# Vector-engine totals for the third token group of each routed-expert piece, with their semaphore bookkeeping

A Trainium2 kernel in raw Bass, reviewed for correctness before it was run.

## The reference

~~~python
import numpy as np
import jax
import jax.numpy as jnp
def _softmax(x, axis=-1):
    return jax.nn.softmax(x, axis=axis)
def _gelu(x):
    return jax.nn.gelu(x, approximate=True)
def _silu(x):
    return jax.nn.silu(x)
def _sigmoid(x):
    return jax.nn.sigmoid(x)
def _layernorm(x, axis=-1, eps=1e-05):
    m = jnp.mean(x, axis=axis, keepdims=True)
    v = jnp.var(x, axis=axis, keepdims=True)
    return (x - m) / jnp.sqrt(v + eps)
def _scatter_add(tgt, idx, src, axis=0):
    return tgt.at[idx].add(src)
def _segment_sum(src, seg, n):
    return jax.ops.segment_sum(src, seg, n)
kernel_name = 'mk_recurrent_d1_jaxref_r2_116360'
def setup_inputs(seed: int=0):
    np.random.seed(seed)
    _w = jnp.asarray
    def _L0_attn_setup():
        import jax, jax.numpy as jnp
        import numpy as np
        def log_g(x):
            return jnp.where(x >= 0, jnp.log(jax.nn.relu(x) + 0.5), -jax.nn.softplus(-x))
        def _reference_tuple_inner(x, W1, b1, W2, b2, init_h):
            B, S, _ = x.shape
            Din = init_h.shape[0]
            proj = x @ W1 + b1
            hidden, forget_gate, input_gate = jnp.split(proj, 3, axis=-1)
            diff = jax.nn.softplus(-forget_gate) - jax.nn.softplus(-input_gate)
            log_coeffs = -jax.nn.softplus(diff)
            log_val_coeffs = -jax.nn.softplus(-diff)
            log_values = log_val_coeffs + log_g(hidden)
            prev_log_hidden = jnp.broadcast_to(log_g(init_h), (B, 1, Din))
            log_values = jnp.concatenate([prev_log_hidden, log_values], axis=1)
            log_coeffs = jnp.pad(log_coeffs, ((0, 0), (1, 0), (0, 0)))
            a_star = jnp.cumsum(log_coeffs, axis=1)
            log_h = a_star + jax.lax.cumlogsumexp(log_values - a_star, axis=1)
            out_h = jnp.exp(log_h[:, -S:])
            next_hidden = out_h[:, -1:]
            next_log_hidden = log_h[:, -1:]
            out = out_h @ W2 + b2
            return (out, next_hidden, next_log_hidden)
        key = jax.random.key(seed)
        ks = jax.random.split(key, 6)
        B, S, D, Din = (4, 2048, 512, 1024)
        x = jax.random.normal(ks[0], (B, S, D), jnp.float32)
        s1 = 1.0 / np.sqrt(D)
        W1 = jax.random.normal(ks[1], (D, 3 * Din), jnp.float32) * s1
        b1 = jax.random.normal(ks[2], (3 * Din,), jnp.float32) * s1
        b1 = b1.at[Din:2 * Din].add(1.0)
        s2 = 1.0 / np.sqrt(Din)
        W2 = jax.random.normal(ks[3], (Din, D), jnp.float32) * s2
        b2 = jax.random.normal(ks[4], (D,), jnp.float32) * s2
        init_h = jax.random.normal(ks[5], (Din,), jnp.float32)
        return {'x': x, 'W1': W1, 'b1': b1, 'W2': W2, 'b2': b2, 'init_h': init_h}
    _L0_attn_in = _L0_attn_setup()
    def _L0_ffn_setup():
        import jax, jax.numpy as jnp
        import numpy as np
        H = 512
        I = 1024
        E = 32
        B, S = (4, 1024)
        def _grouped_mm(a, w, group_sizes):
            return jax.lax.ragged_dot(a, w, group_sizes)
        def _swiglu(x, gw, uw, dw):
            return jax.nn.silu(x @ gw) * (x @ uw) @ dw
        key = jax.random.key(seed)
        ks = jax.random.split(key, 8)
        scale = 0.02
        inp = {'hidden_states': jax.random.normal(ks[0], (B, S, H), dtype=jnp.float32), 'gate_w': jax.random.normal(ks[1], (H, E), dtype=jnp.float32) * scale, 'shared_gate_w': jax.random.normal(ks[2], (H, I), dtype=jnp.float32) * scale, 'shared_up_w': jax.random.normal(ks[3], (H, I), dtype=jnp.float32) * scale, 'shared_down_w': jax.random.normal(ks[4], (I, H), dtype=jnp.float32) * scale, 'routed_gate_w': jax.random.normal(ks[5], (E, H, I), dtype=jnp.float32) * scale, 'routed_up_w': jax.random.normal(ks[6], (E, H, I), dtype=jnp.float32) * scale, 'routed_down_w': jax.random.normal(ks[7], (E, I, H), dtype=jnp.float32) * scale}
        return inp
    _L0_ffn_in = _L0_ffn_setup()
    _d = {'L0_attn_x': _L0_attn_in['x'], 'L0_attn_W1': _L0_attn_in['W1'], 'L0_attn_b1': _L0_attn_in['b1'], 'L0_attn_W2': _L0_attn_in['W2'], 'L0_attn_b2': _L0_attn_in['b2'], 'L0_attn_init_h': _L0_attn_in['init_h'], 'L0_ffn_gate_w': _L0_ffn_in['gate_w'], 'L0_ffn_shared_gate_w': _L0_ffn_in['shared_gate_w'], 'L0_ffn_shared_up_w': _L0_ffn_in['shared_up_w'], 'L0_ffn_shared_down_w': _L0_ffn_in['shared_down_w'], 'L0_ffn_routed_gate_w': _L0_ffn_in['routed_gate_w'], 'L0_ffn_routed_up_w': _L0_ffn_in['routed_up_w'], 'L0_ffn_routed_down_w': _L0_ffn_in['routed_down_w']}
    _x0 = _d['L0_attn_x']
    _d['L0_attn_x'] = jax.random.normal(jax.random.fold_in(jax.random.key(seed), 1), (8, 1024, 512), dtype=_x0.dtype)
    del _x0
    return _d
def reference(L0_attn_x, L0_attn_W1, L0_attn_b1, L0_attn_W2, L0_attn_b2, L0_attn_init_h, L0_ffn_gate_w, L0_ffn_shared_gate_w, L0_ffn_shared_up_w, L0_ffn_shared_down_w, L0_ffn_routed_gate_w, L0_ffn_routed_up_w, L0_ffn_routed_down_w):
    def _L0_attn_ref(x, W1, b1, W2, b2, init_h):
        import jax, jax.numpy as jnp
        import numpy as np
        def log_g(x):
            return jnp.where(x >= 0, jnp.log(jax.nn.relu(x) + 0.5), -jax.nn.softplus(-x))
        def _reference_tuple_inner(x, W1, b1, W2, b2, init_h):
            B, S, _ = x.shape
            Din = init_h.shape[0]
            proj = x @ W1 + b1
            hidden, forget_gate, input_gate = jnp.split(proj, 3, axis=-1)
            diff = jax.nn.softplus(-forget_gate) - jax.nn.softplus(-input_gate)
            log_coeffs = -jax.nn.softplus(diff)
            log_val_coeffs = -jax.nn.softplus(-diff)
            log_values = log_val_coeffs + log_g(hidden)
            prev_log_hidden = jnp.broadcast_to(log_g(init_h), (B, 1, Din))
            log_values = jnp.concatenate([prev_log_hidden, log_values], axis=1)
            log_coeffs = jnp.pad(log_coeffs, ((0, 0), (1, 0), (0, 0)))
            a_star = jnp.cumsum(log_coeffs, axis=1)
            log_h = a_star + jax.lax.cumlogsumexp(log_values - a_star, axis=1)
            out_h = jnp.exp(log_h[:, -S:])
            next_hidden = out_h[:, -1:]
            next_log_hidden = log_h[:, -1:]
            out = out_h @ W2 + b2
            return (out, next_hidden, next_log_hidden)
        return _reference_tuple_inner(x, W1, b1, W2, b2, init_h)[0]
    def _L0_ffn_ref(hidden_states, gate_w, shared_gate_w, shared_up_w, shared_down_w, routed_gate_w, routed_up_w, routed_down_w):
        import jax, jax.numpy as jnp
        import numpy as np
        H = 512
        I = 1024
        E = 32
        B, S = (4, 1024)
        def _grouped_mm(a, w, group_sizes):
            return jax.lax.ragged_dot(a, w, group_sizes)
        def _swiglu(x, gw, uw, dw):
            return jax.nn.silu(x @ gw) * (x @ uw) @ dw
        b, s, h = hidden_states.shape
        x = hidden_states.reshape(-1, h)
        shared_out = _swiglu(x, shared_gate_w, shared_up_w, shared_down_w)
        logits = x @ gate_w
        topk_ids = jnp.argmax(logits, axis=-1)
        topk_val = jnp.max(logits, axis=-1)
        scores = jax.nn.sigmoid(topk_val)[:, None]
        xs = x * scores
        tokens_per_expert = jnp.zeros((E,), jnp.int32).at[topk_ids].add(1)
        order = jnp.argsort(topk_ids)
        sorted_x = xs[order]
        g = _grouped_mm(sorted_x, routed_gate_w, tokens_per_expert)
        u = _grouped_mm(sorted_x, routed_up_w, tokens_per_expert)
        d = _grouped_mm(jax.nn.silu(g) * u, routed_down_w, tokens_per_expert)
        inv = jnp.argsort(order)
        routed_out = d[inv]
        return (shared_out + routed_out).reshape(b, s, h)
    x = L0_attn_x
    xn = _layernorm(x, axis=-1)
    s = _L0_attn_ref(xn, L0_attn_W1, L0_attn_b1, L0_attn_W2, L0_attn_b2, L0_attn_init_h)
    g = _silu(_L0_ffn_ref(xn, L0_ffn_gate_w, L0_ffn_shared_gate_w, L0_ffn_shared_up_w, L0_ffn_shared_down_w, L0_ffn_routed_gate_w, L0_ffn_routed_up_w, L0_ffn_routed_down_w))
    x = x + s * g
    return x
_drawn_inputs = setup_inputs
def setup_inputs(seed=0):
    import zlib
    import numpy as np
    out = dict(_drawn_inputs(seed))
    spreads = {}
    factors = {'L0_attn_W1': 4.117,
     'L0_attn_b1': 8.0,
     'L0_attn_b2': 8.0,
     'L0_attn_init_h': 8.0,
     'L0_ffn_gate_w': 3.762,
     'L0_ffn_routed_gate_w': 3.751,
     'L0_ffn_routed_up_w': 3.713,
     'L0_ffn_routed_down_w': 3.707,
     'L0_ffn_shared_gate_w': 3.348,
     'L0_ffn_shared_up_w': 3.277,
     'L0_ffn_shared_down_w': 3.277}
    for name, (base, spread) in spreads.items():
        noise = np.random.default_rng([zlib.crc32(name.encode()), seed]).standard_normal(out[name].shape)
        drawn = base * np.exp(spread * noise) if base else spread * noise
        out[name] = jnp.asarray(drawn.astype(out[name].dtype))
    for name, factor in factors.items():
        out[name] = (out[name] * factor).astype(out[name].dtype)
    return out
~~~

## The kernel before

This version failed with a data race:

~~~text
RaceCondition: Single-core race (core 0)
READ(yo2_4355) without proper synchronization with prior op WRITE(yo2_4355) which is DVE instruction #2142, but this READ is only synchronized with DVE instructions through #2140.
Prior Instruction I-9852 : DVE TensorTensor wait:S[yo_free]>=R[DVE_tmp_9787] out=[dt.float32@yo2_4355_set:[[512, 64], [1, 512]]] in=[dt.float32@bank7_set:[[512, 64], [1, 512]], dt.float32@shared_and_s2_4359_set:[[1024, 64], [1, 512]]] op=AluOpType.add  update:S[half_summed]++1
Current Instruction I-9853 : DVE TensorTensor out=[dt.float32@yo2_4355_set:[[512, 64], [1, 512]]] in=[dt.float32@bank7_set+32768:[[512, 64], [1, 512]], dt.float32@yo2_4355_set:[[512, 64], [1, 512]]] op=AluOpType.add  update:S[z_done2]++1
~~~

Parts that the change does not touch are left out, as marked.

~~~python
from contextlib import ExitStack
import concourse.bass as bass
from concourse import mybir
ALU = mybir.AluOpType
ACT = mybir.ActivationFunctionType
F32 = mybir.dt.float32
F32R = mybir.dt.float32r
BF16 = mybir.dt.bfloat16
I32 = mybir.dt.int32
U32 = mybir.dt.uint32
AX_X = mybir.AxisListType.X
P = 128
CHUNK = 512
TILES = CHUNK // P
EPS = 1e-5
UNIT = 32
PIECE = 384
SIZES = (8, 10, 12)
class Shapes:
    def __init__(self, x, W1, gate_w, sgw):
        self.B, self.S, self.D = x.shape
        self.T = self.B * self.S
# ... lines 23 to 29 left out
        self.NT = self.T // P
        self.NU = self.T // UNIT + self.E * SIZES[0]
        self.MOST = (self.T - 1) // PIECE
        self.ROWS = self.NU * UNIT // P + 1
class Kit:
# ... lines 35 to 41 left out
    def sb(self, name, shape, dt=F32):
        return self.ctx.enter_context(self.nc.sbuf_tensor(name, shape, dt))
    def ps(self, name, shape, dt=F32):
        return self.ctx.enter_context(self.nc.psum_tensor(name, shape, dt))
    def sem(self, name):
        self.sems.append(self.nc.alloc_semaphore(name))
        return self.sems[-1]
def settle(eng, settled):
    eng.sem_inc(settled, 1)
def matmul_pairs(pe, out, w, x, start, stop):
    pe.matmul(out, w[0], x[0], start=start, stop=False)
# ... lines 53 to 58 left out
def at_least(eng, sem, value):
    if not isinstance(value, int) or value > 0:
        eng.wait_ge(sem, value)
FIRST_PIECE, FIRST_UNIT, FIRST_THIRD, FULL, LAST = range(5)
def shared_sweep(nc, z, x, gate_w, sgw, suw, sdw, xT, xT_dram, xs_dram, ss_dram, onehot, ident, tok_dram,
                 slot, token, plan, b1, b1s, init_h, i0):
    NT, T = z.NT, z.T
    N = NT * z.E
    KD, NI, E, D, I, NCH = z.KD, z.NI, z.E, z.D, z.I, z.NCH
# ... lines 68 to 70 left out
    with ExitStack() as ctx:
# ... lines 72 to 75 left out
        QC = I // TILES
# ... lines 77 to 79 left out
        HALF = TILES // 2
# ... lines 81 to 114 left out
        TB = CHUNK // E
        pieces = [(t, min(t + TB, NT)) for t in range(0, NT, TB)]
        assert len(pieces) <= 4 and N <= TILES * D
        flat = lambda a: a.rearrange("p q d -> p (q d)")[:, 0:N]
        tot = flat(x_in[:, 0]).rearrange("p (e t) -> p e t", e=E)
        incl = flat(x_in[:, 1]).rearrange("p (e t) -> p e t", e=E)
# ... lines 121 to 142 left out
        def turned(c, q):
            if isinstance(c, int) and c == 0 and q > 0:
                return (psG[0], psG[1], psU[0])[q - 1][:].rearrange("p (k t) -> p k t", k=KD)
            return psT[:]
        def late(c):
            return not (isinstance(c, int) and c < 2)
        def by_quarter(row):
            return row.rearrange("p (k a i) -> p a k i", k=KD, a=KD)
# ... lines 151 to 154 left out
        def by_expert(c):
            if isinstance(c, int) and c == 0:
                return onehot[0:2 * E].rearrange("p t e -> p (t e)")[:, N - 2 * CHUNK:N].bitcast(F32)
            return h[0:2 * E, 0]
        def turned_after(c, b):
            after = (2, 3, 5, 6)
            return after.index(b) if b in after else None
        assert KD == TILES and D == KD * P and P == KD * 32
        x0_loaded = [k.sem(f"x0_loaded{q}") for q in range(TILES - 1)]
# ... lines 164 to 224 left out
        def weights(c, b, split):
            if isinstance(c, int) and c == 0:
                if b % 2 == 0 and b + 2 < NI:
                    split((0, b // 2 + 1))
# ... lines 229 to 232 left out
        def _(sp):
# ... lines 234 to 252 left out
            def one(c, j, it, more, more2):
                if more and late(c + 1):
                    quarters(c + 1, 0)
                if more2 and not (isinstance(c, int) and c == 0):
                    load(*nxt2(c, j, it))
                if more and late(c + 1):
# ... lines 259 to 344 left out
        def _(act):
# ... lines 346 to 353 left out
            def x_hi(c, j, it, q):
                if late(c):
                    act.wait_ge(quarters_turned, (c - 2) * TILES + q + 1)
                else:
                    act.wait_ge(xpose_done, c * TILES + q + 1)
                if q == 0:
# ... lines 360 to 375 left out
            def one(c, j, it, more, more2):
                for b in range(NI):
# ... lines 378 to 381 left out
                    if b >= 1:
                        h_hi(c, b - 1)
                    if more and turned_after(c, b) is not None:
                        x_hi(*nxt(c, j, it), turned_after(c, b))
                    weights(c, b, hi)
                    if b == 2 and isinstance(c, int) and c == 0:
                        scores(c, j, it)
                h_hi(c, NI - 1)
# ... lines 390 to 408 left out
        def _(dve):
# ... lines 410 to 414 left out
            def stats_of(c, j, it, q):
                if isinstance(c, int) and c == 0:
                    dve.wait_ge((x0_loaded + x_loaded[0:1])[q], 16)
                elif q == 0:
# ... lines 419 to 499 left out
            def sort(b):
# ... lines 501 to 505 left out
                elif b == 3:
                    dve.wait_ge(piece_read, len(pieces))
                    fl = lambda a: a.rearrange("p e t -> p (e t)")
                    link(dve.tensor_tensor_scan(fl(incl), fl(tot), fl(tot), 0.0, ALU.add, ALU.max))
                elif b == 4:
# ... lines 511 to 519 left out
                elif b == 5:
# ... lines 521 to 524 left out
                    link(dve.tensor_copy(plan[:, LAST], last_i[:]))
                    link(dve.tensor_scalar(plan[:, LAST], plan[:, LAST], 1.0, float(SIZES[0]), ALU.add, ALU.max))
                    for size, wanted in zip(SIZES[1:], SIZES):
                        for n in range(wanted + 1, size):
                            link(dve.scalar_tensor_tensor(plan[:, LAST], plan[:, LAST], float(n), plan[:, LAST],
                                                          ALU.is_equal, ALU.add))
# ... lines 531 to 555 left out
            def one(c, j, it, more, more2):
                for b in range(NI):
                    if not more:
                        sort(b)
                    h_mul(c, b)
                    if b >= 1:
                        h_lo(c, b - 1)
                    if b == 2 and isinstance(c, int) and c == 0:
                        route(c, j, it)
                    if more and late(c + 1) and turned_after(c, b + 1) is not None:
                        turn(*nxt(c, j, it), turned_after(c, b + 1))
                    if more and turned_after(c, b) is not None:
                        x_lo(*nxt(c, j, it), turned_after(c, b))
                    weights(c, b, lo)
                    if isinstance(c, int) and c == 0:
                        if b == 0:
                            experts_out(c, j, it)
                        elif b == 1:
                            normalise(*nxt(c, j, it))
                    if more2 and b >= NI - TILES and not (isinstance(c, int) and c == 0):
                        stats_of(*nxt2(c, j, it), b - NI + TILES)
                h_lo(c, NI - 1)
                if more2 and isinstance(c, int) and c == 0:
                    for q in range(TILES):
                        stats_of(*nxt2(c, j, it), q)
# ... lines 581 to 586 left out
                if more:
                    route(*nxt(c, j, it))
                if not more:
                    slots()
            def start(c):
# ... lines 592 to 604 left out
        def _(pe):
            pe.wait_ge(const_done, 4)
            def transposes(c, j, it, q):
                pe.wait_ge(xn_done, c * TILES + q + 1)
                if not (isinstance(c, int) and c == 0):
                    pe.wait_ge(xlo_done, c * TILES + q)
                    if q == 0:
# ... lines 612 to 630 left out
            def sort(b):
                cols = onehot[:].rearrange("p t e -> p (t e)")
                for w, b0, n0 in ((ones, 0, 0), (before, 5, len(pieces))):
                    here = range(2 * (b - b0), min(2 * (b - b0) + 2, len(pieces))) if b0 <= b < b0 + 2 else ()
                    for n in here:
                        t0, t1 = pieces[n]
# ... lines 637 to 643 left out
            def one(c, j, it, more, more2):
                first = isinstance(c, int) and c == 0
                for b in range(NI):
                    cols = slice(b * P, (b + 1) * P)
# ... lines 648 to 657 left out
                    if first and b == 1:
                        turn_logits(c, j, it)
                    if more and not late(c + 1) and turned_after(c, b) is not None:
                        transposes(*nxt(c, j, it), turned_after(c, b))
                    if not more:
                        sort(b)
                if more:
                    router(*nxt(c, j, it))
                if not more:
                    pe.wait_ge(piece_read, 2 * len(pieces))
                for q in range(TILES):
# ... lines 669 to 684 left out
def recurrence(nc, k, z, place, banks, xT, xT_dram, W1, b1s, W2, b2, i0, ss_dram, slot, token, tok_dram, plan,
               orders, listed, orders_done, lists_done):
    KD, NB, D, B, NCH = z.KD, z.NB, z.D, z.B, z.NCH
    CPS = z.S // CHUNK
    assert CPS == 2 and B >= 2
    UPS = CPS * NB
    SLOTS = UPS - 5
    ss_t = ss_dram.rearrange("(t p) d -> t p d", p=P)
    GI, GF, GH = 2, 1, 0
    SIGMOID_SET, TINY = "sigmoid_and_others", 1e-30
# ... lines 695 to 812 left out
    def scalar(act, in_last):
# ... lines 814 to 828 left out
        def body(u0, seq, first):
            act.preload_act_table_set(SIGMOID_SET)
            for n in range(UPS):
# ... lines 832 to 834 left out
                act.activation(lf[:], bank(n, 0)[:], ACT.Sigmoid, bias=bias(GF, kb)).then_inc(sf_done, 1)
                if not (first and n == 0):
                    split(U - 1)
                act.wait_ge(i_mm, U + 1)
# ... lines 839 to 850 left out
                if first and n + 2 < NB:
                    hi(n + 2)
                if isinstance(seq, int) and seq == B - 1 and n == UPS - 5:
                    in_last(act)
        body(0, 0, True)
# ... lines 856 to 859 left out
    def vector(dve, after_lists, in_last, after_last):
# ... lines 861 to 863 left out
        def scan(U, n):
# ... lines 865 to 872 left out
            dve.wait_ge(lo_done, U)
            first = start if n < NB else state
            dve.tensor_tensor_scan(hs[:], pa[:], qb[:], first[:, kb:kb + 1], ALU.mult, ALU.add)\
                .then_inc(scan_done, 1)
# ... lines 877 to 879 left out
        def output(c):
            for q in range(TILES):
                if q < TILES - 1:
                    dve.wait_ge(y_mm, c * (TILES - 1) + q + 1)
                else:
                    dve.wait_ge(out_mm, (c + 1) * NB)
                dve.wait_ge(y_stored[q], c * 16)
# ... lines 887 to 904 left out
        def begin_list():
            dve.wait_ge(rows_set, 3)
            dve.tensor_tensor(last_place[:], plan[0:1, FIRST_PIECE], plan[0:1, FULL], ALU.add)
            dve.tensor_scalar(less[:], plan[0:1, LAST], -1.0, float(SIZES[-1]), ALU.mult, ALU.add)
            dve.memset(piece_expert[:], -1.0)
            listing(dve.memset(piece_less[:], 0.0))
# ... lines 911 to 916 left out
        def end_list():
            listing(dve.tensor_scalar(piece_less[:], piece_less[:], -1.0, float(SIZES[-1]), ALU.mult, ALU.add))
            dve.tensor_copy(listed[:, 0], piece_expert[:]).then_inc(lists_done, 1)
            dve.tensor_copy(listed[:, 1], piece_less[:]).then_inc(lists_done, 1)
        begin_list()
        def body(u0, seq, first):
            for n in range(UPS):
                U, kb = u0 + n, n % NB
                lag = not (first and n == 0)
                if lag:
                    scan(U - 1, (n - 1) % UPS)
# ... lines 928 to 946 left out
                if first and n >= NB:
                    for e in range((n - NB) * z.E // NB, (n - NB + 1) * z.E // NB):
                        list_expert(e)
                    if n == UPS - 1:
                        end_list()
                        after_lists(dve)
                if isinstance(seq, int) and seq == B - 1 and n == UPS - 4:
                    in_last(dve)
        body(0, 0, True)
# ... lines 956 to 962 left out
    def tensor(pe, before_last):
# ... lines 964 to 967 left out
        def outputs(U, n, c):
            kb = n % NB
            pe.wait_ge(hi_done, U + 1)
            if isinstance(U, int) and U < NB:
                pe.wait_ge(w2_lo, U + 1)
            if kb == 0:
# ... lines 974 to 992 left out
        def body(u0, seq, first):
            for n in range(UPS):
# ... lines 995 to 997 left out
                if first and n < NB:
                    pe.wait_ge(w1_lo, n + 1)
                if not (first and n < 2):
                    pe.wait_ge(g_done, U - 1)
                gate_mm(n, 0, GF, j, f_mm)
# ... lines 1003 to 1005 left out
                gate_mm(n, 2, GH, j, h_mm)
                if not (first and n == 0):
                    outputs(U - 1, (n - 1) % UPS, seq * CPS + (n - 1) // NB)
        sequences(pe, body)
        before_last(pe)
        outputs(B * UPS - 1, UPS - 1, NCH - 1)
    UNITS = B * UPS
# ... lines 1013 to 1017 left out
def recurrent_and_routed(nc, z, base, x, xT, xT_dram, W1, b1s, W2, b2, i0, slot, token, plan,
                         rgw, ruw, rdw, xs_dram, ss_dram, tok_dram, orders, listed, ident, out):
    KD, NI, D, E, T, NU = z.KD, z.NI, z.D, z.E, z.T, z.NU
    GROUPS = PIECE // P
    STEP = P // UNIT
    NQ = NI // 2
    KH = NI // 2
    MOST = z.MOST
    LEAST, MOST_UNITS = SIZES[0], SIZES[-1]
    D0, D1 = NQ, NQ + 1
    PARTS = NQ + 2
    RING = 3
    OWN = (NQ - 1, D0, D1)
    WIDE = (GROUPS - 1) * STEP + 1
    assert SIZES[1] * UNIT == 2 * P + P // 2 and NI == 8 and PARTS == 2 * RING and NU % UNIT == 0 and NU <= D
    x_rows = x.rearrange("b s d -> (b s) d")
    out_rows = out.rearrange("b s d -> (b s) d")
    with ExitStack() as ctx:
        k = Kit(nc, ctx)
        def place(name, shape, kib, dt=F32):
            return nc.alloc_sbuf_tensor_at(name, shape, dt, offset=base + int(kib * 1024))
        banks = [k.ps(f"bank{n}", [P, 512]) for n in range(8)]
        k.sb("region", [P, (198 - 32) * 256])
# ... lines 1041 to 1062 left out
        at_out = k.sb("at_out", [P, WIDE], I32)
        by_block = lambda bank: bank[:].rearrange("p (k t) -> p k t", k=KD)
        psX = by_block(banks[0])
        psG, psU, psY = banks[1:3], banks[3:5], banks[5:8]
# ... lines 1067 to 1089 left out
        beside = k.sem("remainder_beside")
        half_summed = k.sem("half_summed")
        sg_done = k.sem("tsg_done")
        h_done = k.sem("th_done")
# ... lines 1094 to 1102 left out
        def third(eng, n, there, absent):
            if isinstance(n, int):
                return there() if n > 2 * STEP else absent()
            with eng.If(n > 2 * STEP):
                there()
            with eng.Else():
                absent()
        def by_size(eng, n, body, sizes=SIZES):
            if len(sizes) == 1:
                return body(sizes[0])
            half = len(sizes) // 2
            with eng.If(n < sizes[half]):
                by_size(eng, n, body, sizes[:half])
            with eng.Else():
                by_size(eng, n, body, sizes[half:])
        def experts(eng, piece, own):
            def expert(e, split):
                p = order(eng, FIRST_PIECE, e, 0, E + MOST)
                full = order(eng, FULL, e, 0, MOST)
                n = order(eng, LAST, e, LEAST, MOST_UNITS)
                first = isinstance(e, int) and e == 0
                with eng.If(full > 0):
                    if first:
                        for q in OWN:
                            own(q)
                    with eng.Fori(0, MOST) as i:
                        with eng.If(full > i):
                            piece(p + i, e, MOST_UNITS, False, None)
                piece(p + full, e, n, split, full if first else None)
            eng.wait_ge(orders_done, 1)
            settle(eng, settled)
# ... lines 1134 to 1142 left out
        def bank_x(p, g):
            return first_turned(g) if isinstance(p, int) and p == 0 else psX
        def raw_of(q, e):
            return first_raw[q][:] if isinstance(e, int) and e == 0 else raw[q % RING][:]
        def part(q, e):
            if q < D0:
# ... lines 1149 to 1153 left out
        def load_part(sp, q, e):
            for m, w in enumerate(part(q, e)):
                dst = pair(raw_of(q, e))[:, m] if q < D0 else raw_of(q, e)[:, 2 * m:2 * m + 2, :]
                sp.dma_start(dst, w).then_inc(raw_loaded[q], 16)
        @block.sync
        def _(sp):
# ... lines 1160 to 1180 left out
            with sp.Fori(2, E) as e:
                for q in range(PARTS):
                    if q < RING:
                        sp.wait_ge(wlo_done[q + RING], 2 * e)
                    else:
                        sp.wait_ge(wlo_done[q - RING], 2 * e + 2)
                    load_part(sp, q, e)
        HALVES = (slice(0, 2), slice(2, 4))
# ... lines 1189 to 1199 left out
        def _(pool):
# ... lines 1201 to 1235 left out
            def targets(p, u, third):
# ... lines 1237 to 1240 left out
                pool.wait_ge(at_out_done, p + 1)
                pool.sem_inc(yo_free, 1)
            def scatter(p, g, rows):
                pool.wait_ge(yo_done[g], p + 1)
# ... lines 1245 to 1248 left out
            def scatters(p, n):
                for g in range(2):
                    scatter(p, g, P)
                if isinstance(n, int):
                    return scatter(p, 2, P)
                with pool.If(n > 2 * STEP):
                    by_size(pool, n, lambda size: scatter(p, 2, size * UNIT - 2 * P), SIZES[1:])
            def landed(p):
                for g in range(GROUPS):
# ... lines 1258 to 1260 left out
            def expert(e):
# ... lines 1262 to 1264 left out
                full = order(pool, FULL, e, 0, MOST)
                n = order(pool, LAST, e, LEAST, MOST_UNITS)
                SIZE = MOST_UNITS
                with pool.If(full > 0):
# ... lines 1269 to 1281 left out
            with pool.Fori(0, E - 1) as e:
                expert(e)
            total, third, n = expert(E - 1)
            for g in range(GROUPS):
                pool.wait_ge(xg_loaded[g], (total + 1) * 16)
            for g in range(2):
                pool.wait_ge(out_stored[g], (total + 1) * 16)
            settle(pool, settled)
            with pool.If(n > 2 * STEP):
# ... lines 1291 to 1298 left out
        def _(act):
# ... lines 1300 to 1302 left out
            def own(q):
                split_hi(act, q, 0)
            recurrence_scalar(act, lambda act: own(0))
            act.sem_inc(sg_done, 2)
            for g in range(GROUPS):
                x_hi(0, g)
            for q in range(1, NQ - 1):
                own(q)
            def piece(p, e, n, split, full):
                def silu(b):
                    act.wait_ge(g_mm, p * NI + b + 1)
                    act.wait_ge(h_done, p * NI + b + 1)
                    act.activation(sg[b % 2][:], psG[b % 2][:, 0:PIECE], ACT.Silu).then_inc(sg_done, 1)
                def h_hi(b):
                    act.wait_ge(h_done, p * NI + b + 3)
                    if b < KH:
                        act.wait_ge(d0_mm, p * 2 + 2)
                    else:
                        for g in range(GROUPS):
                            act.wait_ge(y_mm[g], p + 1)
                    act.activation(hT[:, 0, b], h[b % 2][:], ACT.Copy).then_inc(hhi, 1)
                def hi(q, halves=(0, 1)):
                    if split:
                        if halves[0] == 1:
                            pass
                        elif q < D0:
                            act.wait_ge(u_mm, p * NI + 2 * q + 2)
                        elif q == D0:
                            act.wait_ge(d0_mm, p * 2 + 4)
                        else:
                            for g in range(GROUPS):
                                act.wait_ge(y_mm[g], p + 2)
                        split_hi(act, q, e + 1, halves)
                first = full is not None
                for b in range(NI):
                    silu(b)
                    if first and b == NI - 2:
                        hi(0)
                    if not first and b >= 2:
                        hi(b // 2 - 1, (b % 2,))
                    if b == NI - 1:
                        act.wait_ge(u_mm, p * NI + NI)
                        x_hi(p + 1, 0)
                    h_hi(b)
                    if first and b in (0, 2, 4):
                        own_part(act, own, OWN[b // 2], full)
                if first:
                    hi(1)
                    x_hi(p + 1, 1)
                    hi(2)
                    x_hi(p + 1, 2)
                    hi(NQ - 1)
                else:
                    hi(NQ - 1, (0,))
                    x_hi(p + 1, 1)
                    hi(NQ - 1, (1,))
                    x_hi(p + 1, 2)
                hi(D0)
                def gated(g):
                    act.wait_ge(z_done[g], p + 2)
                    act.activation(yo[g][:], yo[g][:], ACT.Silu).then_inc(zs_done[g], 1)
                gated(0)
                gated(1)
                third(act, n, lambda: gated(2), lambda: act.sem_inc(zs_done[2], 1))
                hi(D1)
            experts(act, piece, own)
        @block.vector
        def _(dve):
            def x_lo(p, g):
                dve.wait_ge(xhi, p * GROUPS + g + 1)
                dve.tensor_tensor(xT[:, 1, :, turned(g)], bank_x(p, g), xT[:, 0, :, turned(g)], ALU.subtract)\
                    .then_inc(xlo, 1)
            def own(q):
                split_lo(dve, q, 0)
            def tables(dve):
                dve.wait_ge(places_loaded, 16 * STEP)
                dve.transpose(scatter_at[:, 0:NU], places[:].rearrange("p j r -> p (j r)")).then_inc(table, 1)
                dve.memset(gather_at[:, NU:NU + 16], 0).then_inc(table, 1)
                dve.memset(scatter_at[:, NU:NU + 16], T).then_inc(table, 1)
                dve.wait_ge(table, 3)
                dve.tensor_scalar(gather_at[:, 0:NU], scatter_at[:, 0:NU], T - 1, None, ALU.min).then_inc(table, 1)
            def tokens(dve):
                dve.wait_ge(*freed["scan"])
                dve.sem_inc(h_done, 1)
                for g in range(GROUPS):
                    x_lo(0, g)
                own(1)
            recurrence_vector(dve, tables, lambda dve: own(0), tokens)
            dve.wait_ge(*freed["outputs"])
            dve.sem_inc(h_done, 1)
            for g in range(GROUPS):
                dve.sem_inc(z_done[g], 1)
            for q in range(2, NQ - 1):
                own(q)
            def piece(p, e, n, split, full):
                first = full is not None
                def h_mul(b):
                    dve.wait_ge(sg_done, p * NI + b + 3)
                    dve.wait_ge(u_mm, p * NI + b + 1)
                    if b >= 1:
                        dve.wait_ge(hlo, p * NI + b)
                    if b >= 2:
                        dve.wait_ge(beside, p * NI + b - 1)
                    dve.tensor_tensor(h[b % 2][:], sg[b % 2][:], psU[b % 2][:, 0:PIECE], ALU.mult).then_inc(h_done, 1)
                def remainder_beside(b):
                    if isinstance(n, int):
                        return dve.sem_inc(beside, 1)
                    with dve.If(n < MOST_UNITS):
                        few = slice(2 * P, 2 * P + P // 2)
                        dve.tensor_tensor(hT[:, 0, b, 2 * P + P // 2:3 * P], h[b % 2][:, few], hT[:, 0, b, few],
                                          ALU.subtract).then_inc(beside, 1)
                    with dve.Else():
                        dve.sem_inc(beside, 1)
                def h_lo(b):
                    dve.wait_ge(hhi, p * NI + b + 1)
                    dve.tensor_tensor(hT[:, 1, b], h[b % 2][:], hT[:, 0, b], ALU.subtract).then_inc(hlo, 1)
                def lo(q, halves=(0, 1)):
                    if split:
                        split_lo(dve, q, e + 1, halves)
                def total_packed():
                    dve.wait_ge(y_mm[2], p + 2)
                    dve.wait_ge(ss_loaded[2], (p + 1) * 16)
                    dve.wait_ge(yo_free, p + 1)
                    dve.tensor_tensor(yo[2][0:P // 2], psY[2][0:P // 2], ss[2][0:P // 2, 0:D], ALU.add)\
                        .then_inc(half_summed, 1)
                    dve.tensor_tensor(yo[2][0:P // 2], psY[2][P // 2:P], yo[2][0:P // 2], ALU.add).then_inc(z_done[2], 1)
                def total(g):
                    dve.wait_ge(y_mm[g], p + 2)
                    dve.wait_ge(ss_loaded[g], (p + 1) * 16)
                    dve.wait_ge(yo_free, p + 1)
                    dve.tensor_tensor(yo[g][:], psY[g][:], ss[g][:, 0:D], ALU.add).then_inc(z_done[g], 1)
                def result(g):
                    dve.wait_ge(zs_done[g], p + 1)
                    dve.tensor_tensor(yo[g][:], yo[g][:], ss[g][:, D:2 * D], ALU.mult).then_inc(zm_done[g], 1)
                    dve.wait_ge(zm_done[g], p + 1)
                    dve.wait_ge(xr_loaded[g], (p + 1) * 16)
                    dve.tensor_tensor(yo[g][:], yo[g][:], xr[g][:], ALU.add).then_inc(yo_done[g], 1)
                for b in range(NI):
                    h_mul(b)
                    if b >= 1:
                        remainder_beside(b - 1)
                    if b == NI - 1:
                        x_lo(p + 1, 0)
                    h_lo(b)
                    if first and b in (0, 2, 4):
                        own_part(dve, own, OWN[b // 2], full)
                    if not first and b >= 2:
                        lo(b // 2 - 1, (b % 2,))
                dve.wait_ge(hlo, p * NI + NI)
                settle(dve, settled)
                remainder_beside(NI - 1)
                if first:
                    lo(0)
                    x_lo(p + 1, 1)
                    lo(1)
                    x_lo(p + 1, 2)
                    lo(2)
                    lo(NQ - 1)
                else:
                    lo(NQ - 1, (0,))
                    x_lo(p + 1, 1)
                    lo(NQ - 1, (1,))
                    x_lo(p + 1, 2)
                lo(D0)
                def absent():
                    dve.sem_inc(z_done[2], 1)
                    dve.sem_inc(zm_done[2], 1)
                    dve.sem_inc(yo_done[2], 1)
                def last():
                    by_size(dve, n, lambda size: total(2) if size == MOST_UNITS else total_packed(), SIZES[1:])\
                        if not isinstance(n, int) else total(2)
                    result(2)
                total(0)
                total(1)
                result(0)
                result(1)
                third(dve, n, last, absent)
                lo(D1)
            experts(dve, piece, own)
        @block.tensor
        def _(pe):
            def turn_x(p, g):
                pe.wait_ge(xg_loaded[g], (p + 1) * 16)
                at_least(pe, xlo, p * GROUPS + g)
                for kb in range(KD):
                    mm = pe.transpose(psX[:, kb, :], xg[g][:, kb * P:(kb + 1) * P], ident[:])
                mm.then_inc(turned_x, 1)
            def passed_x(p, g):
                pe.wait_ge(xlo, p * GROUPS + g)
                pe.sem_inc(turned_x, 1)
            def first_turns(pe):
                for g in range(GROUPS):
                    pe.wait_ge(xg_loaded[g], 16)
                    pe.wait_ge(*freed[("bank 0", "bank 2", "bank 3")[g]])
                    for kb in range(KD):
                        mm = pe.transpose(first_turned(g)[:, kb, :], xg[g][:, kb * P:(kb + 1) * P], ident[:])
                    mm.then_inc(turned_x, 1)
            recurrence_tensor(pe, first_turns)
            pe.sem_inc(d0_mm, 2)
            for g in range(GROUPS):
                pe.sem_inc(y_mm[g], 1)
            pe.wait_ge(*freed["bank 1"])
            pe.wait_ge(orders_done, 1)
            pe.wait_ge(lists_done, 2)
            settle(pe, settled)
            def up_part(p, e, n):
                N = n * UNIT
                def up(b, m, bank, done):
                    q, cols = b // 2, slice(b % 2 * P, b % 2 * P + P)
                    for kb in range(KD):
                        mm = matmul_pairs(pe, bank[b % 2][:, 0:N],
                                          [pair(w[q][:])[:, m, kb, cols] for w in (whi, wlo)],
                                          [xT[:, a, kb, 0:N] for a in range(2)], kb == 0, kb == KD - 1)
                    mm.then_inc(done, 1)
                for b in range(NI):
                    if b % 2 == 0:
                        pe.wait_ge(wlo_done[b // 2], 2 * e + 2)
                    pe.wait_ge(sg_done, p * NI + b + 1)
                    up(b, 0, psG, g_mm)
                    pe.wait_ge(h_done, p * NI + b + 1)
                    up(b, 1, psU, u_mm)
                    if b == NI - 2:
                        turn_x(p + 1, 0)
            def packed(p, half):
                q = D0 + half
                pe.wait_ge(beside, p * NI + (half + 1) * KH)
                for kb in range(KH):
                    b = half * KH + kb
                    for w in (whi, wlo):
                        mm = pe.matmul(psY[2][:], hT[:, 0, b, 2 * P:3 * P], w[q][:, kb, :],
                                       start=b == 0 and w is whi, stop=b == NI - 1 and w is wlo)
                return mm
            def down_third(p, n, half, done):
                with pe.If(n > 2 * STEP):
                    by_size(pe, n, lambda size: (down(half, 2) if size == MOST_UNITS else packed(p, half)).then_inc(done, 1),
                            SIZES[1:])
                with pe.Else():
                    pe.sem_inc(done, 1)
            def down(half, g):
                q = D0 + half
                for kb in range(KH):
                    b = half * KH + kb
                    for a, w in ((0, whi), (0, wlo), (1, whi)):
                        mm = pe.matmul(psY[g][:], hT[:, a, b, g * P:(g + 1) * P], w[q][:, kb, :],
                                       start=b == 0 and a == 0 and w is whi, stop=b == NI - 1 and a == 1)
                return mm
            total = order(pe, FIRST_PIECE, E - 1, 0, E + MOST) + order(pe, FULL, E - 1, 0, MOST) + 1
            with pe.Fori(0, E + MOST) as p:
                with pe.If(total > p):
                    e = pe.value_load(listed[0:1, 0, bass.ds(p, 1)], min_val=0, max_val=E - 1)
                    n = pe.value_load(listed[0:1, 1, bass.ds(p, 1)], min_val=LEAST, max_val=MOST_UNITS)
                    pe.wait_ge(xlo, (p + 1) * GROUPS)
                    by_size(pe, n, lambda size: up_part(p, e, size))
                    pe.wait_ge(wlo_done[D0], 2 * e + 2)
                    pe.wait_ge(hlo, p * NI + KH)
                    pe.wait_ge(z_done[0], p + 1)
                    down(0, 0)
                    turn_x(p + 1, 1)
                    pe.wait_ge(z_done[1], p + 1)
                    down(0, 1).then_inc(d0_mm, 1)
                    pe.wait_ge(z_done[2], p + 1)
                    down_third(p, n, 0, d0_mm)
                    ahead = pe.value_load(listed[0:1, 1, bass.ds(p + 1, 1)], min_val=LEAST, max_val=MOST_UNITS)
                    third(pe, ahead, lambda: turn_x(p + 1, 2), lambda: passed_x(p + 1, 2))
                    pe.wait_ge(wlo_done[D1], 2 * e + 2)
                    pe.wait_ge(hlo, p * NI + NI)
                    for g in range(2):
                        down(1, g).then_inc(y_mm[g], 1)
                    down_third(p, n, 1, y_mm[2])
def moe_recurrent_kernel(nc, x, W1, b1, W2, b2, init_h, gate_w, sgw, suw, sdw, rgw, ruw, rdw, out):
    z = Shapes(x, W1, gate_w, sgw)
    xT_dram = nc.dram_tensor("xT_dram", [z.NCH, P, 2, z.KD, CHUNK], F32).ap()
    xs_dram = nc.dram_tensor("xs_dram", [z.T, z.D], F32).ap()
    ss_dram = nc.dram_tensor("ss_dram", [z.T, 2 * z.D], F32).ap()
    tok_dram = nc.dram_tensor("tok_dram", [z.ROWS * P, 1], I32).ap()
    with ExitStack() as ctx:
        k = Kit(nc, ctx)
        ident = k.sb("ident", [P, P])
        b1s = k.sb("b1s", [P, 3 * z.NB])
        i0 = k.sb("init_h_by_channel", [P, z.NB])
        slot = k.sb("slot", [P, z.NT], I32)
        token = k.sb("token", [P, z.NT], I32)
        plan = k.sb("plan", [P, 5, z.E])
        orders = k.sb("orders", [1, 5, z.E], I32)
        listed = k.sb("listed", [1, 2, z.E + z.MOST + 1], I32)
        base = (nc.sbuf_base + 31) // 32 * 32
        xT = [k.sb(f"xT{j}", [P, 2, z.KD, CHUNK], F32R) for j in range(2)]
        assert nc.sbuf_base == base + 32 * 1024
        with nc.sbuf_tensor("onehot", [P, z.NT, z.E], BF16) as onehot:
# ... lines 1592 to 1595 left out
_INS = ["L0_attn_x", "L0_attn_W1", "L0_attn_b1", "L0_attn_W2", "L0_attn_b2", "L0_attn_init_h",
        "L0_ffn_gate_w", "L0_ffn_shared_gate_w", "L0_ffn_shared_up_w", "L0_ffn_shared_down_w",
        "L0_ffn_routed_gate_w", "L0_ffn_routed_up_w", "L0_ffn_routed_down_w"]
def kernel(**inputs):
# ... lines 1600 to 1604 left out
    for name in _INS:
        a = np.ascontiguousarray(inputs[name])
        arrays[f"in_{name}"] = a
        args.append(nc.dram_tensor(f"in_{name}", a.shape, mybir.dt.from_np(a.dtype), kind="ExternalInput").ap())
    args.append(nc.dram_tensor("out_0", inputs["L0_attn_x"].shape, F32, kind="ExternalOutput").ap())
# ... lines 1610 to 1613 left out
~~~

## The change

When a piece holds 320 tokens, the third group's down projection is packed: the high parts of 64 tokens use PSUM rows 0 to 63 and their remainders use rows 64 to 127. VectorE then adds the two halves and the shared output in two steps through `yo[2]`. The change makes the second step wait on `half_summed` for the first. It also advances `half_summed` once in every piece of any size, so that `p + 1` is the right count to wait for.

~~~diff
--- before.py
+++ after.py
@@ -1424,8 +1424,9 @@
                     dve.wait_ge(ss_loaded[2], (p + 1) * 16)
                     dve.wait_ge(yo_free, p + 1)
                     dve.tensor_tensor(yo[2][0:P // 2], psY[2][0:P // 2], ss[2][0:P // 2, 0:D], ALU.add)\
                         .then_inc(half_summed, 1)
+                    dve.wait_ge(half_summed, p + 1)
                     dve.tensor_tensor(yo[2][0:P // 2], psY[2][P // 2:P], yo[2][0:P // 2], ALU.add).then_inc(z_done[2], 1)
                 def total(g):
                     dve.wait_ge(y_mm[g], p + 2)
                     dve.wait_ge(ss_loaded[g], (p + 1) * 16)
@@ -1464,14 +1465,22 @@
                     lo(NQ - 1, (1,))
                     x_lo(p + 1, 2)
                 lo(D0)
                 def absent():
+                    dve.sem_inc(half_summed, 1)
                     dve.sem_inc(z_done[2], 1)
                     dve.sem_inc(zm_done[2], 1)
                     dve.sem_inc(yo_done[2], 1)
+                def total_of(size):
+                    if size < MOST_UNITS:
+                        return total_packed()
+                    dve.sem_inc(half_summed, 1)
+                    total(2)
                 def last():
-                    by_size(dve, n, lambda size: total(2) if size == MOST_UNITS else total_packed(), SIZES[1:])\
-                        if not isinstance(n, int) else total(2)
+                    if isinstance(n, int):
+                        total_of(n)
+                    else:
+                        by_size(dve, n, total_of, SIZES[1:])
                     result(2)
                 total(0)
                 total(1)
                 result(0)
~~~

## The check

The check is the build for the chip, then a run in the instruction-level simulator with its race detector on. The run must end, and the outputs must be finite and agree with the reference within bounds. The ways it can end:

A. it passes
B. a data race: two accesses to the same memory (SBUF, PSUM or DRAM) that nothing orders, a PSUM bank conflict among them
C. a semaphore race: a wait that different increments can meet, or an increment or clear that is not ordered with a wait and can change what the wait sees
D. deadlock or hang: instructions wait on each other for ever, whether the build finds the cycle, the simulator stops, or the run times out
E. NaN or inf turns up in an output or on the way
F. wrong values: finite, but they differ from the reference by more than the check allows
G. a read of memory that was never written or still holds another tile's data, or an access out of bounds
H. the build refuses the kernel: no space, an operand or instruction that the hardware rules do not allow, or a check of the builder such as low-precision accumulation
I. the chip stops the program with an error

## The review, before the run

**The reported race.** The first add writes `yo[2][0:P // 2]` and increments `half_summed`. The second add reads the same bytes on the same engine. The Trainium skill's page on VectorE perf modes says the drain between DVE operations does not make a same-engine read-after-write safe. The new `dve.wait_ge(half_summed, p + 1)` sits directly before the reader, and the producer itself carries the increment, so the pair is ordered.

**Counts on `half_summed`.** `third(dve, n, last, absent)` splits on `n > 8`.
- n = 8: `absent` adds 1.
- n = 10: `by_size` over (10, 12) takes `n < 12`, and `total_packed` adds 1 through its first add.
- n = 12, from a register or as the Python integer of full pieces: `total_of` adds 1, then runs `total(2)`.

Every piece therefore adds exactly one. Before piece p the count is p, and the wait for p + 1 can be met only by that piece's first add. All increments and waits are on VectorE, and a packed increment is waited for before a later `sem_inc`. No two increments can meet one wait, and the awaited add precedes the wait, so there is no deadlock.

**Seeds.** `half_summed` has no initial increment, unlike `z_done`, which starts at 1 and is awaited at p + 2. `p + 1` is right.

**PSUM bank of `psY[2]`.** PE writes it after `z_done[2] >= p + 1`. VectorE reads after `y_mm[2] >= p + 2`, with one seed. `z_done[2]` now rises only after both reads have finished. Safe.

**Packed operand.** `remainder_beside(b)` overwrites columns 320:384 of `hT[:, 0, b]`, which `h_lo(b)` reads.
- In the loop, `h_mul(b + 1)` first waits `hlo >= p*8 + b + 1`. The last block has `dve.wait_ge(hlo, p * NI + NI)`.
- PE waits `beside >= p*8 + 4` for the first half and `p*8 + 8` for the second.
- In the next piece, ACT's rewrite of `hT` waits for `h_done` and for `d0_mm` or `y_mm`. This also covers n = 8, where PE never waits on `beside`.
- The reuse of `h[1]` after the last remainder is covered by later VectorE waits such as `zm_done[0]`.

**Values.** Rows 0:64 hold hi·(whi + wlo) and rows 64:128 hold lo·(whi + wlo). Their sum plus `ss[2][0:64, 0:D]` is the wanted total. `scatter(p, 2, 10*32 - 256)` asks for exactly 64 rows.

**Operands.** The second add reads PSUM from partition 64 and SBUF from partition 0. It has only one SBUF input, so the quadrant hang rule for two SBUF inputs does not apply. The earlier version had this same instruction and reached the race detector, so the build accepts it.

**Least trusted place.** After a packed total, `gated(2)` runs Silu over all of `yo[2][:]`, and `result(2)` does likewise, but only rows 0:64 were written in this piece. The first piece with a third group may well be packed, since mean expert load is 8192/32 = 256 tokens. Rows 64:128 then hold whatever earlier phases left. If those bytes were never written, they are NaN. The layout lines are not shown. However, `place` reuses the region that the sweep and recurrence fill tightly, so old finite data is the likelier content, and those rows are never scattered. Ordering is sound: ACT follows `z_done[2]`, which follows `yo_free`. This code lies past the old stopping point, so the previous run did not exercise it.

**Other reuse of `yo[2]`.** Both kinds of total wait `yo_free >= p + 1`. `result(2)` waits for `zs_done`, `zm_done` and `xr_loaded`. Safe.

**Stale columns.** Silu reads `psG` columns 0:384 even when only 256 or 320 are fresh. That code is unchanged, and the earlier run had passed it by the time it reached the packed add.

The added wait closes the reported hazard, every branch is balanced, and no other unsynchronised VectorE read-after-write appears in the packed path.

Chances: A 74%, B 8%, C 2%, D 3%, E 4%, F 3%, G 5%, H 1%, I 0%.

Forecast: A

## The result

The version read memory that it had not written, or went out of bounds.

~~~text
RuntimeError: Attempt to read data for sbuf tensor yo2_4355 (id: 115) accessed memory that's potentially conflicting with
  - w2_hi_4310 (line 1038, 
~~~

## The repair

A later version passed the same check. Against the failing version:

~~~diff
--- before.py
+++ after.py
@@ -1417,19 +1417,19 @@
                     dve.wait_ge(hhi, p * NI + b + 1)
                     dve.tensor_tensor(hT[:, 1, b], h[b % 2][:], hT[:, 0, b], ALU.subtract).then_inc(hlo, 1)
                 def lo(q, halves=(0, 1)):
                     if split:
                         split_lo(dve, q, e + 1, halves)
                 def total_packed():
                     dve.wait_ge(y_mm[2], p + 2)
                     dve.wait_ge(ss_loaded[2], (p + 1) * 16)
                     dve.wait_ge(yo_free, p + 1)
-                    dve.tensor_tensor(yo[2][0:P // 2], psY[2][0:P // 2], ss[2][0:P // 2, 0:D], ALU.add)\
+                    dve.tensor_tensor(yo[2][:], psY[2][:], ss[2][:, 0:D], ALU.add)\
                         .then_inc(half_summed, 1)
                     dve.wait_ge(half_summed, p + 1)
                     dve.tensor_tensor(yo[2][0:P // 2], psY[2][P // 2:P], yo[2][0:P // 2], ALU.add).then_inc(z_done[2], 1)
                 def total(g):
                     dve.wait_ge(y_mm[g], p + 2)
                     dve.wait_ge(ss_loaded[g], (p + 1) * 16)
                     dve.wait_ge(yo_free, p + 1)
                     dve.tensor_tensor(yo[g][:], psY[g][:], ss[g][:, 0:D], ALU.add).then_inc(z_done[g], 1)
                 def result(g):
~~~

## Why

The fault is a mismatch between the rows that the packed branch writes and the rows that its consumers read.

`total_packed` writes half of the tile. Its first add has the output `yo[2][0:P // 2]`, and so does the second. With `P = 128`, only partitions 0 to 63 are written. The second add then raises `z_done[2]`.

The consumers take the whole tile. In ScalarE's `gated(2)`, `act.wait_ge(z_done[g], p + 2)` is followed by `act.activation(yo[g][:], yo[g][:], ACT.Silu)`, which reads 128 partitions. `result(2)` on VectorE does the same with `yo[g][:]`. Nothing in the packed branch writes partitions 64 to 127.

Those partitions were not blank. The tool names `w2_hi_4310` at line 1038. Counting back from the marker for lines 1041 to 1062, line 1038 is the `nc.alloc_sbuf_tensor_at` return inside `place`, which is passed to `recurrence`. So `w2_hi` lies at a fixed offset in a shared region, and its bytes overlap those of `yo2`. The part of the message that is shown names `w2_hi` as a tensor in conflict, and the simulator refused a read through `yo2`.

The order of events follows from the code:

1. A piece with n = 10 reaches `third(dve, n, last, absent)`, and `total_of(10)` calls `total_packed`.
2. The first add writes rows 0 to 63 and raises `half_summed`. The new wait holds the second add until then.
3. Of `yo[2]`, the second add reads only rows 0 to 63, which are written, and it raises `z_done[2]`.
4. `gated(2)` reads rows 0 to 127 and meets rows that still belong to `w2_hi`.

No piece before this one can have run `total(2)`. That branch writes `yo[2][:]` and would have given all 128 rows to `yo2`. Pieces with n = 8 do not touch the tile.

The earlier version had the same half-tile write and the same full-tile read. It stopped at the data race on the second add, one step before this read.

The repair changes one line. The first add becomes `dve.tensor_tensor(yo[2][:], psY[2][:], ss[2][:, 0:D], ALU.add)`. All 128 rows of `yo[2]` are then written in every packed piece before `z_done[2]` rises.

The new source rows are available. `packed` uses 128 stationary columns, `hT[:, 0, b, 2 * P:3 * P]`, with `psY[2][:]` as output, so rows 64 to 127 of the bank hold the remainder products. `result(2)` already reads `ss[2]` over all rows, in columns `D:2 * D`, and `total(2)` reads all rows of columns `0:D`.

Rows 0 to 63 get the same values as before. Rows 64 to 127 get a remainder product plus an unrelated shared row, and `scatter(p, 2, size * UNIT - 2 * P)` asks for only 64 rows. The repair is a real cure in that every byte `gated(2)` reads now has a writer in the same piece.

The `half_summed` wait, the extra `sem_inc` calls and `total_of` did not cause this failure; with the race closed, the run could reach it. They remain in the version that passed.

The tool text is cut off. It names neither the reading instruction nor any further overlapping tensor. That the reader is `gated(2)` is deduced from the code. The lines that place `yo` and `w2_hi` are left out above.

## On a chip

Probably only the checker objects: the chip would apply Silu to old `w2_hi` bytes in partitions 64 to 127 and then drop those rows. This rests on the code, where the scatter call asks for 64 rows, and on the Trainium skill's page on VectorE perf modes, which says each VectorE partition lane is independent; Silu is elementwise, so it does not mix rows either. The body of `scatter` is left out and no run on a chip is shown.

## The review in hindsight

The review found the right place and named it as least trusted: `gated(2)` reads all of `yo[2][:]` "but only rows 0:64 were written in this piece". It even foresaw that the first piece with a third group could be packed. It then gave G 5% and forecast A.

The step that went wrong is this: "`place` reuses the region that the sweep and recurrence fill tightly, so old finite data is the likelier content, and those rows are never scattered." About the contents of those rows the review asked whether they could be NaN and whether they could reach the output, not whether they still belonged to another tensor. It assumed that old finite data is a harmless thing to read. Data left by another tensor at an overlapping address is what the simulator refuses, so the sentence offered as reassurance was the description of the fault.

The code showed the mismatch before any run, though whether a packed piece comes before any `total(2)` depends on the routing of the tokens. `total_packed` writes `yo[2][0:P // 2]`, `gated` reads `yo[g][:]` with no test on size, and `place` allocates at fixed offsets that two phases share. The review itself noted that the previous run had not exercised this code, so that run gave no cover.

The work on `half_summed` was right: the version that passed keeps those lines unchanged.

## What to carry to other kernels

When a branch writes only part of a tile, compare its write range with the read range of every consumer, including those on other engines that do not know which branch ran. Where tiles are placed at shared addresses, a ScalarE or VectorE read of another tensor's old finite data in the unwritten part is itself a fault for the simulator, even if the rows are discarded later. After a repair that lets a run get further, read the next consumers as code never run before.
